# A change to a kernel

A Trainium2 kernel in raw Bass. Each change is traced through the code before it is run; then its result is given, and at the end why.

## The inputs

The reference program's inputs, by name, type and shape:

~~~text
x: float32 [16, 112, 112, 96]
L0_conv_qkv_w: float32 [96, 288]
L0_conv_qkv_b: float32 [288]
L0_conv_proj_w: float32 [96, 96]
L0_conv_proj_b: float32 [96]
L0_conv_rel_bias: float32 [169, 3]
L0_conv_ln1_g: float32 [96]
L0_conv_ln1_b: float32 [96]
L0_conv_ln2_g: float32 [96]
L0_conv_ln2_b: float32 [96]
L0_conv_fc1_w: float32 [96, 384]
L0_conv_fc1_b: float32 [384]
L0_conv_fc2_w: float32 [384, 96]
L0_conv_fc2_b: float32 [96]
L1_conv_dw_kernel: float32 [3, 3, 1, 96]
L1_conv_dw_bias: float32 [96]
L1_conv_pw_kernel: float32 [1, 1, 96, 96]
L1_conv_pw_bias: float32 [96]
L1_conv_gamma: float32 [96]
L1_conv_beta: float32 [96]
L1_conv_moving_mean: float32 [96]
L1_conv_moving_var: float32 [96]
~~~

## The kernel

This version passes the check below. Parts that the changes do not touch are left out, as marked.

~~~python
from contextlib import ExitStack
import numpy as np
import concourse.bass as bass
from concourse import mybir
ALU = mybir.AluOpType
ACT = mybir.ActivationFunctionType
F32 = mybir.dt.float32
AX_X = mybir.AxisListType.X
WS, SHIFT = 7, 3
NT = WS * WS
HW, C, HEADS = 112, 96, 3
HD = C // HEADS
NWIN = HW // WS
TOK = WS * HW
PT_ = WS * NWIN
HALF = TOK // 2
HID = 4 * C
MC = HID // 128
PAIRS = NWIN // 2
PAIR = 64 + NT
SLOTS = HEADS * PAIRS
QUADS = PAIRS // 2
HALVES = ((0, 4), (4, 3))
SCALE = float(HD) ** -0.5
LN_EPS, BN_EPS = 1e-4, 1e-3
MASKED = -100.0
MAP_W = HW + 2
AREA = 10
AREAS = 5
TOP_ROWS, LOW_ROWS = 5, 2
ACT_NORM = HALVES[0][1]
BIAS_LOADS = NT + 1
UNROLL = 4
def swin_conv_kernel(nc, x, qkv_w, qkv_b, proj_w, proj_b, rel_bias_rt, ln1_g, ln1_b, ln2_g, ln2_b,
                     fc1_w, fc1_b, fc2_w, fc2_b, dw_kernel, dw_bias, pw_kernel, pw_bias, gamma, beta,
                     moving_mean, moving_var, eye, rolled_eye, mask, head_blocks, out):
    B = x.shape[0]
    NS = B * NWIN
    x_chunks = x.rearrange("b h (c j) f -> (b h c) (j f)", j=WS)
    out_rows = out.rearrange("b h w f -> (b h) w f")
    def nth(strip, tiles, tile):
        if strip > NS - 1:
            return tiles * NS
        return tiles * strip + tile + 1
    def wait(eng, sem, count):
        if count <= 0:
            return
        eng.wait_ge(sem, count)
    def has(strip):
        return 0 <= strip < NS
    def steps(eng, step, first=-2):
        for t in range(first, NS + 4):
            step(t, t % UNROLL)
    def area_of_strip(s):
        image, k = divmod(s, NWIN)
        if k == 0:
            return (3 + image % 2) * AREA
        return (2 if k == NWIN - 1 else k % 2) * AREA
    def area_below_strip(s):
        image, k = divmod(s, NWIN)
        return area_of_strip(image * NWIN + (k + 1) % NWIN)
    with ExitStack() as ctx:
        def sb(name, *shape):
            return ctx.enter_context(nc.sbuf_tensor(name, list(shape), F32))
        def sem(name):
            return ctx.enter_context(nc.semaphore(name))
        ident = sb("ident", 128, 128)
        roll = sb("roll", PT_, PT_)
# ... lines 69 to 71 left out
        w1 = sb("w1", C, HID)
        w2 = sb("w2", 128, MC, C)
        wpw = sb("wpw", C + 1, C)
        taps = sb("taps", C, 9)
        cols = sb("cols", C, 8)
# ... lines 77 to 80 left out
        x_in = sb("x_in", PT_, 4, WS, C)
        xn = sb("xn", PT_, WS, C)
        x1 = sb("x1", PT_, WS, C)
        x1n = sb("x1n", PT_, WS, C)
        o_tile = sb("o_tile", HW, 2, WS, C)
# ... lines 86 to 90 left out
        probT = sb("probT", PAIR, HEADS, QUADS, PAIR)
        attnT = sb("attnT", C + 1, NT, NWIN)
        x1T = sb("x1T", C, TOK)
        hT = sb("hT", 128, MC, TOK)
        acc = sb("acc", C + 1, 2, WS, HW)
        ymap = sb("ymap", C, AREAS * AREA, MAP_W)
# ... lines 97 to 99 left out
        ln = [{name: sb(f"{name}{i}", PT_, *shape) for name, shape in
               (("stats", (WS, 6)), ("sum", (WS,)), ("diff", (WS,)), ("dev", (WS,)), ("between", (WS,)),
                ("within", (WS,)), ("minus_mean", (WS,)), ("var_eps", (WS,)), ("rstd", (WS,)),
                ("offset", (WS,)))} for i in (1, 2)]
        bank = [ctx.enter_context(nc.psum_tensor(f"bank{i}", [128, 512], F32)) for i in range(8)]
# ... lines 105 to 109 left out
        out_stored = [sem(f"out_stored{i}") for i in range(2)]
        xt_psum, q_psum, k_psum, v_psum = sem("xt_psum"), sem("q_psum"), sem("k_psum"), sem("v_psum")
        s_psum, pt_psum, o_psum, proj_psum = sem("s_psum"), sem("pt_psum"), sem("o_psum"), sem("proj_psum")
        x1t_psum, h_psum, y_psum, yt_psum = sem("x1t_psum"), sem("h_psum"), sem("y_psum"), sem("yt_psum")
        pw_psum = sem("pw_psum")
        xt_ready, q_ready, k_copied, exp_done = sem("xt_ready"), sem("q_ready"), sem("k_copied"), sem("exp_done")
        pt_ready, o_ready, x1t_ready = sem("pt_ready"), sem("o_ready"), sem("x1t_ready")
        h_ready, ymap_ready, out_ready = sem("h_ready"), sem("ymap_ready"), sem("out_ready")
        xn_ready, x1n_ready = sem("xn_ready"), sem("x1n_ready")
        s_biased, max_ready, sum_done, rec_ready = sem("s_biased"), sem("max_ready"), sem("sum_done"), sem("rec_ready")
        v_ready, y_ready, x1_ready = sem("v_ready"), sem("y_ready"), sem("x1_ready")
        stats_done = [sem("stats1_done"), sem("stats2_done")]
        parts_done = [sem("parts1_done"), sem("parts2_done")]
        halves_done = [sem("halves1_done"), sem("halves2_done")]
        ln_ready = [sem("ln1_ready"), sem("ln2_ready")]
        tap_done = sem("tap_done")
# ... lines 126 to 128 left out
        xn_rest, x1n_rest = sem("xn_rest"), sem("x1n_rest")
# ... lines 130 to 185 left out
            def step(t, phase):
                load(t, phase)
                store(t, phase)
# ... lines 189 to 209 left out
        def _(pe):
# ... lines 211 to 226 left out
            def scores(t):
                if not has(t):
                    return
                wait(pe, q_ready, nth(t, 2, 1))
                wait(pe, k_copied, nth(t, 2, 1))
                wait(pe, xt_ready, nth(t + 1, 2, 1))
                wait(pe, y_ready, nth(t - 2, 2, 1))
                wait(pe, pt_ready, nth(t - 1, 3, 0))
                for p in range(PAIRS):
                    for side in range(2):
                        at = slice((2 * p + side) * NT, (2 * p + side + 1) * NT)
                        for h in range(HEADS):
# ... lines 239 to 242 left out
            def queries_keys(t):
                if not has(t + 1):
                    return
                wait(pe, xt_ready, nth(t + 1, 2, 1))
                for u in range(2):
                    wait(pe, pt_ready, nth(t - 1, 3, u + 1))
                    wait(pe, ymap_ready, nth(t - 2, 2, u))
                    pe.matmul(bank[3 + u][0:C, 0:HALF], wqkv[:, 0:C], xT[:, u * HALF:(u + 1) * HALF],
                              start=True, stop=True).then_inc(q_psum, 1)
                for u in range(2):
                    if u == 0:
                        wait(pe, x1_ready, nth(t - 1, 2, 0))
                    else:
                        wait(pe, o_ready, nth(t - 1, 1, 0))
                    pe.matmul(bank[5 + u][0:C, 0:HALF], wqkv[:, C:2 * C], xT[:, u * HALF:(u + 1) * HALF],
                              start=True, stop=True).then_inc(k_psum, 1)
            def values(t, i):
                if not has(t + 1):
                    return
                wait(pe, s_biased, nth(t, 3, i + 1))
                for q in range(2 * i, 2 * i + 2):
                    for side in range(2):
                        for odd in range(2):
                            w = 4 * q + 2 * odd + side
                            at = (2 * (q % 2) + side) * C
                            mm = pe.matmul(bank[1 + i][64 * odd:64 * odd + NT, at:at + C],
                                           xT[:, w * NT:(w + 1) * NT], wqkv[:, 2 * C:], start=True, stop=True)
                mm.then_inc(v_psum, 1)
            def turn_x1(t):
                if not has(t - 1):
                    return
                for i, (js, b) in enumerate(((range(4, 7), 0), (range(0, 4), 7))):
                    if i == 0:
                        wait(pe, x1n_rest, nth(t - 1, 1, 0))
                        wait(pe, s_biased, nth(t, 3, 0))
                    else:
                        wait(pe, x1n_ready, nth(t - 1, 1, 0))
                        wait(pe, x1_ready, nth(t - 1, 2, 1))
                    for a, j in enumerate(js):
                        mm = pe.transpose(bank[b][0:C, a * PT_:(a + 1) * PT_], x1n[:, j, :], ident[0:PT_, 0:PT_])
                    mm.then_inc(x1t_psum, 1)
            def hidden(t, half):
                if not has(t - 1):
                    return
                for i in range(MC * half, MC * (half + 1)):
                    m = i % MC
                    first, n = ((0, 4), (4, 3))[half]
                    if m == 0:
                        wait(pe, x1t_ready, nth(t - 1, 2, 1 - half))
                    if i < 2:
                        wait(pe, k_copied, nth(t + 1, 2, i))
                    elif i == 2:
                        wait(pe, x1t_ready, nth(t - 1, 2, 1))
                    else:
                        wait(pe, h_ready, nth(t - 1, 6, i - 3))
                    pe.matmul(bank[5 + i % 3][:, 0:n * PT_], w1[:, m * 128:(m + 1) * 128],
                              x1T[:, first * PT_:(first + n) * PT_], start=True, stop=True).then_inc(h_psum, 1)
            def second_layer(t):
                if not has(t - 1):
                    return
                for half, (first, n) in enumerate(((0, 4), (4, 3))):
                    wait(pe, h_ready, nth(t - 1, 6, 3 * half + 2))
                    if half == 0:
                        wait(pe, x1t_ready, nth(t - 1, 2, 0))
                    else:
                        wait(pe, v_ready, nth(t + 1, 2, 0))
                        wait(pe, s_biased, nth(t, 3, 1))
                    for a in range(n):
                        j = first + a
                        for m in range(MC):
                            mm = pe.matmul(bank[half][0:PT_, a * C:(a + 1) * C], hT[:, m, j * PT_:(j + 1) * PT_],
                                           w2[:, m, :], start=(m == 0), stop=(m == MC - 1))
                    mm.then_inc(y_psum, 1)
            prob_flat = prob[0:PAIR].rearrange("p a m -> p (a m)")
            def turn_probs(t, h):
                wait(pe, p_ready, nth(t, 3, h))
                if h == 0:
                    wait(pe, v_ready, nth(t + 1, 2, 1))
                else:
                    wait(pe, q_ready, nth(t + 1, 2, h - 1))
                    wait(pe, out_ready, nth(t - 4, 2, h - 1))
                for q in range(QUADS):
                    mm = pe.transpose(bank[2 + h][0:PAIR, q * PAIR:(q + 1) * PAIR],
                                      prob_flat[:, (h * PAIRS + 2 * q) * 64:][:, 0:PAIR],
                                      ident[0:PAIR, 0:PAIR])
                mm.then_inc(pt_psum, 1)
# ... lines 329 to 340 left out
                                           probT[rows, h, q, 64 * side:64 * side + NT], start=True, stop=True)
                if h == HEADS - 1:
                    mm.then_inc(o_psum, 1)
            def turn_x(t, i):
                if not has(t + 2):
                    return
                wait(pe, xn_ready, nth(t + 2, 1, 0))
                wait(pe, xn_rest, nth(t + 2, 1, 0))
                js, perm, b = ((range(3, 7), ident[0:PT_, 0:PT_], 7), (range(0, 3), roll[:], 0))[i]
                if i == 0:
                    wait(pe, h_ready, nth(t - 1, 6, 5))
                else:
                    wait(pe, y_ready, nth(t - 1, 2, 0))
                for a, j in enumerate(js):
                    mm = pe.transpose(bank[b][0:C, a * PT_:(a + 1) * PT_], xn[:, j, :], perm)
                mm.then_inc(xt_psum, 1)
            def pointwise(t, phase):
                if not has(t - 4):
                    return
                wait(pe, tap_done, nth(t - 4, 9, 8))
                for i, ((first, n), b) in enumerate(zip(HALVES, (3, 4))):
                    wait(pe, q_ready, nth(t + 1, 2, i))
                    wait(pe, ymap_ready, nth(t - 2, 2, 1))
                    wait(pe, out_ready, nth(t - 5, 2, i))
                    for a in range(n):
                        mm = pe.matmul(bank[b][0:HW, a * C:(a + 1) * C], acc[:, phase % 2, first + a, :], wpw[:],
                                       start=True, stop=True)
                    mm.then_inc(pw_psum, 1)
            def turn_y(t):
                if not has(t - 1):
                    return
                for i, (first, n, b) in enumerate(((0, 4, 3), (4, 3, 4))):
                    wait(pe, y_ready, nth(t - 1, 2, i))
                    wait(pe, pt_ready, nth(t, 3, i + 1))
                    wait(pe, out_ready, nth(t - 4, 2, i))
                    for a in range(n):
                        mm = pe.transpose(bank[b][0:C, a * PT_:(a + 1) * PT_], x1[:, first + a, :],
                                          ident[0:PT_, 0:PT_])
                    mm.then_inc(yt_psum, 1)
            def project(t):
                if not has(t):
                    return
                wait(pe, o_ready, nth(t, 1, 0))
                for i, (first, n, b) in enumerate(((0, 4, 5), (4, 3, 7))):
                    if i == 1:
                        wait(pe, xt_ready, nth(t + 2, 2, 0))
                    for a in range(n):
                        j = first + a
                        col = j - SHIFT if j >= SHIFT else j - SHIFT + WS
                        mm = pe.matmul(bank[b][0:PT_, a * C:(a + 1) * C],
                                       attnT[:, col * WS:(col + 1) * WS, :], wproj[:],
                                       start=True, stop=True)
                    mm.then_inc(proj_psum, 1)
            def step(t, phase):
                scores(t)
                queries_keys(t)
                values(t, 0)
                turn_x1(t)
                values(t, 1)
                hidden(t, 0)
                hidden(t, 1)
                pointwise(t, phase)
                second_layer(t)
                turn_x(t, 0)
                if has(t):
                    for h in range(HEADS):
                        turn_probs(t, h)
                turn_x(t, 1)
                if has(t):
                    for h in range(HEADS):
                        weigh_values(t, phase, h)
                turn_y(t)
                project(t)
            steps(pe, step)
        @block.scalar
        def _(act):
# ... lines 417 to 433 left out
            def keys(t, u):
                if not has(t + 1):
                    return
                wait(act, s_psum, nth(t, 1, 0))
                wait(act, k_psum, nth(t + 1, 2, u))
                act.activation(kT[:, u * HALF:(u + 1) * HALF], bank[5 + u][0:C, 0:HALF], ACT.Identity,
                               bias=bqkv[:, 1:2]).then_inc(k_copied, 1)
            def outputs(t, phase):
                if not has(t - 4):
                    return
                slot = phase % 2
                wait(act, out_stored[slot], 32 * ((t - 4) // 2))
                for i, ((first, n), b) in enumerate(zip(HALVES, (3, 4))):
                    wait(act, pw_psum, nth(t - 4, 2, i))
                    act.copy(o_tile[:, slot, first:first + n],
                             bank[b][0:HW, 0:n * C].rearrange("p (r f) -> p r f", r=n)).then_inc(out_ready, 1)
            def normalise(which, s, dst, src, ready):
                b = ln[which]
                wait(act, scale_ready[which], nth(s, 1, 0))
                for j in range(ACT_NORM):
                    last = act.activation(dst[:, j], src[:, j], ACT.Identity, bias=b["offset"][:, j:j + 1],
                                          scale=b["rstd"][:, j:j + 1])
                last.then_inc(ready, 1)
            def x1_turned(t):
                if not has(t - 1):
                    return
                wait(act, h_psum, nth(t - 2, 6, 5))
                for i, (first, n, b) in enumerate(((4, 3, 0), (0, 4, 7))):
                    wait(act, x1t_psum, nth(t - 1, 2, i))
                    act.copy(x1T[:, first * PT_:(first + n) * PT_], bank[b][0:C, 0:n * PT_]).then_inc(x1t_ready, 1)
            def gelus(t):
                if not has(t - 1):
                    return
                act.activation(table_load[:, 1:2], table_load[:, 0:1], ACT.Gelu_apprx_tanh)
                wait(act, y_psum, nth(t - 2, 2, 1))
                for i in range(2 * MC):
                    half, m = i // MC, i % MC
                    first, n = ((0, 4), (4, 3))[half]
                    wait(act, h_psum, nth(t - 1, 6, i))
                    act.activation(hT[:, m, first * PT_:(first + n) * PT_], bank[5 + i % 3][:, 0:n * PT_],
                                   ACT.Gelu_apprx_tanh, bias=bfc1[:, m:m + 1]).then_inc(h_ready, 1)
            def probs_turned(t, h):
                if not has(t):
                    return
                wait(act, o_psum, nth(t - 1, 1, 0))
                wait(act, pt_psum, nth(t, 3, h))
                act.copy(probT[:, h].rearrange("p q n -> p (q n)"), bank[2 + h][0:PAIR, 0:QUADS * PAIR])\
                    .then_inc(pt_ready, 1)
            def attention_out(t):
                if not has(t):
                    return
                wait(act, proj_psum, nth(t - 1, 2, 1))
                wait(act, o_psum, nth(t, 1, 0))
                far = (WS - SHIFT) * WS
                slots = attnT[0:C].rearrange("p n (q o s) -> p o q s n", q=QUADS, o=2)
                outs = [bank[5 + odd][0:C, 0:PAIRS * NT].rearrange("p (q s n) -> p q s n", q=QUADS, s=2)
                        for odd in range(2)]
                for odd in range(2):
                    act.copy(slots[:, odd, :, :, 0:far], outs[odd][:, :, :, 0:far])
                shifted_slots = attnT[0:C].rearrange("p n (q k) -> p q k n", q=QUADS)
                act.copy(shifted_slots[:, :, 1:3, far:], outs[0][:, :, :, far:])
                act.copy(shifted_slots[:, :, 3, far:], outs[1][:, :, 0, far:])
                act.copy(shifted_slots[:, 1:QUADS, 0, far:], outs[1][:, 0:QUADS - 1, 1, far:])
                act.copy(shifted_slots[:, 0, 0, far:], outs[1][:, QUADS - 1, 1, far:]).then_inc(o_ready, 1)
            def x_turned(t, i):
                if not has(t + 2):
                    return
                first, n, b = ((0, 4, 7), (4, 3, 0))[i]
                wait(act, v_psum, nth(t + 1, 2, 1))
                wait(act, xt_psum, nth(t + 2, 2, i))
                src = bank[b][0:C, 0:n * PT_].rearrange("p (n w) -> p n w", w=NWIN)
                dst = xT[:].rearrange("p (w n) -> p n w", w=NWIN)[:, first * WS:(first + n) * WS, :]
                act.copy(dst, src).then_inc(xt_ready, 1)
            def into_map(t, phase):
                if not has(t - 1):
                    return
                s = t - 1
                wait(act, tap_done, nth(t - 3, 9, 8))
                area = area_of_strip(s)
                if s % NWIN == NWIN - 1:
                    parts = [(0, 4, area + 2), (4, 3, area + 7)]
                else:
                    parts = [(0, 7, area + 2)]
                parts.append((5, 2, area_below_strip(s)))
                for i, ((first, n), b) in enumerate(zip(HALVES, (3, 4))):
                    wait(act, yt_psum, nth(s, 2, i))
                    src = bank[b][0:C, 0:n * PT_].rearrange("p (j r c) -> p j r c", j=n, r=WS)
                    for r0, nr, row in parts:
                        dst = ymap[:, row:row + nr, 1:1 + HW].rearrange("p r (c j) -> p j r c", j=WS)
                        last = act.activation(dst[:, first:first + n], src[:, :, r0:r0 + nr, :], ACT.Relu,
                                              bias=cols[:, 4:5])
                    last.then_inc(ymap_ready, 1)
            def step(t, phase):
                queries(t)
                if has(t - 1):
                    wait(act, x1t_psum, nth(t - 2, 2, 1))
                    normalise(1, t - 1, x1n, x1, x1n_ready)
                keys(t, 0)
                x1_turned(t)
                keys(t, 1)
                gelus(t)
                for g in range(3):
                    exps(t, g)
                if has(t + 2):
                    wait(act, xt_psum, nth(t + 1, 2, 1))
                    normalise(0, t + 2, xn, x_in[:, (phase + 2) % UNROLL], xn_ready)
                outputs(t, phase)
                x_turned(t, 0)
                for h in range(HEADS):
                    probs_turned(t, h)
                x_turned(t, 1)
                attention_out(t)
                into_map(t, phase)
            steps(act, step)
        @block.vector
        def _(dve):
            dve.memset(attnT[C:C + 1], 1.0)
            dve.memset(acc[C:C + 1], 1.0)
            dve.memset(ones, 1.0).then_inc(dve_set, 1)
            for b in range(3):
                last = dve.memset(bank[b][:], 0.0)
            last.then_inc(dve_cleared, 1)
            dve.memset(ymap[:], 0.0).then_inc(dve_cleared, 1)
# ... lines 557 to 643 left out
            def values(t, phase, i):
                if not has(t + 1):
                    return
                wait(dve, o_psum, nth(t - 1, 1, 0))
                wait(dve, v_psum, nth(t + 1, 2, i))
                dve.tensor_copy(vw[:, (phase + 1) % 2, 2 * i:2 * i + 2].rearrange("p q s f -> p (q s f)"),
                                bank[1 + i][:, 0:4 * C]).then_inc(v_ready, 1)
            def norm_stats(which, s, src, eps):
                b = ln[which]
                for j in range(WS):
                    last = dve.bn_stats(b["stats"][:, j], src[:, j])
                last.then_inc(stats_done[which], 1)
                st = b["stats"]
                wait(dve, stats_done[which], nth(s, 1, 0))
                dve.tensor_tensor(b["sum"][:], st[:, :, 1], st[:, :, 4], ALU.add)
                dve.tensor_tensor(b["diff"][:], st[:, :, 1], st[:, :, 4], ALU.subtract)
                dve.tensor_tensor(b["dev"][:], st[:, :, 2], st[:, :, 5], ALU.add).then_inc(parts_done[which], 1)
                wait(dve, parts_done[which], nth(s, 1, 0))
                dve.tensor_scalar(b["minus_mean"][:], b["sum"][:], -0.5, None, ALU.mult)
                dve.scalar_tensor_tensor(out=b["between"][:], in0=b["diff"][:], scalar=0.25, in1=b["diff"][:],
                                         op0=ALU.mult, op1=ALU.mult)
                dve.tensor_scalar(b["within"][:], b["dev"][:], 1.0 / C, eps, ALU.mult, ALU.add)\
                    .then_inc(halves_done[which], 1)
                wait(dve, halves_done[which], nth(s, 1, 0))
                dve.tensor_tensor(b["var_eps"][:], b["between"][:], b["within"][:], ALU.add)\
                    .then_inc(ln_ready[which], 1)
# ... lines 670 to 674 left out
                wait(dve, xn_rest, nth(t + 1, 1, 0))
                wait(dve, x_loaded[slot], 32 * ((t + 2) // UNROLL + 1))
                norm_stats(0, t + 2, x_in[:, slot], LN_EPS)
            def add_x1(t):
                if not has(t - 1):
                    return
                wait(dve, x1n_ready, nth(t - 1, 1, 0))
                wait(dve, x1n_rest, nth(t - 1, 1, 0))
                wait(dve, x1_ready, nth(t - 1, 2, 1))
                for i, (first, n) in enumerate(((0, 4), (4, 3))):
                    wait(dve, y_psum, nth(t - 1, 2, i))
                    js = slice(first, first + n)
                    dve.tensor_tensor(x1[:, js], bank[i][0:PT_, 0:n * C].rearrange("p (j f) -> p j f", j=n),
                                      x1[:, js], ALU.add).then_inc(y_ready, 1)
            def add_x(t, phase):
                if not has(t):
                    return
                wait(dve, yt_psum, nth(t - 1, 2, 1))
                for i, (first, n, b) in enumerate(((0, 4, 5), (4, 3, 7))):
                    wait(dve, proj_psum, nth(t, 2, i))
                    js = slice(first, first + n)
                    dve.tensor_tensor(x1[:, js], bank[b][0:PT_, 0:n * C].rearrange("p (j f) -> p j f", j=n),
                                      x_in[:, phase, js], ALU.add).then_inc(x1_ready, 1)
                wait(dve, x1_ready, nth(t, 2, 1))
                norm_stats(1, t, x1, LN_EPS)
            def step(t, phase):
# ... lines 701 to 710 left out
                if t == -1:
                    build_table()
                tap(t, phase, 3)
                tap(t, phase, 4)
                for g in range(3):
                    add_up(t, g)
                add_x1(t)
                for i in range(5, 9):
                    tap(t, phase, i)
                add_x(t, phase)
            steps(dve, step)
        @block.gpsimd
        def _(pool):
# ... lines 724 to 730 left out
            def shift(t, g):
                if not has(t):
                    return
                at = slice(g * PAIRS, (g + 1) * PAIRS)
                wait(pool, max_ready, nth(t, 3, g))
                p = prob[:, at, 0:NT]
                m = smax[:, at].unsqueeze(2).broadcast_to([128, PAIRS, NT])
                pool.tensor_tensor(p, p, m, ALU.subtract).then_inc(shifted, 1)
            def divide(t, g):
                if not has(t):
                    return
                at = slice(g * PAIRS, (g + 1) * PAIRS)
                wait(pool, rec_ready, nth(t, 3, g))
                p = prob[:, at, 0:NT]
                r = srec[:, at].unsqueeze(2).broadcast_to([128, PAIRS, NT])
                pool.tensor_tensor(p, p, r, ALU.mult).then_inc(p_ready, 1)
            def root(which, s, dst, src, done):
                b = ln[which]
                wait(pool, ln_ready[which], nth(s, 1, 0))
                pool.tensor_tensor(b["rstd"][:], b["var_eps"][:], minus_half[0:PT_], ALU.pow)\
                    .then_inc(rstd_done[which], 1)
                wait(pool, rstd_done[which], nth(s, 1, 0))
                pool.tensor_tensor(b["offset"][:], b["minus_mean"][:], b["rstd"][:], ALU.mult)\
                    .then_inc(scale_ready[which], 1)
                for j in range(ACT_NORM, WS):
                    last = pool.tensor_scalar(dst[:, j], src[:, j], b["minus_mean"][:, j:j + 1],
                                              b["rstd"][:, j:j + 1], ALU.add, ALU.mult)
                last.then_inc(done, 1)
            def step(t, phase):
                if has(t - 1):
                    wait(pool, x1t_psum, nth(t - 2, 2, 1))
                    root(1, t - 1, x1n, x1, x1n_rest)
                shift(t, 0)
                shift(t, 1)
                shift(t, 2)
                if has(t + 2):
                    wait(pool, xt_psum, nth(t + 1, 2, 1))
                    root(0, t + 2, xn, x_in[:, (phase + 2) % UNROLL], xn_rest)
                for g in range(3):
                    divide(t, g)
            steps(pool, step)
_F = "float32"
_BLOCK = "L0_conv_"
_CONV = "L1_conv_"
_INS = ([_BLOCK + n for n in ("qkv_w", "qkv_b", "proj_w", "proj_b", "rel_bias", "ln1_g", "ln1_b", "ln2_g", "ln2_b",
# ... lines 776 to 784 left out
    col, row = np.arange(NT) // WS, np.arange(NT) % WS
# ... lines 786 to 796 left out
    first, second = slice(0, NT), slice(64, 64 + NT)
# ... lines 798 to 802 left out
def kernel(**inputs):
# ... lines 804 to 807 left out
    def give(name, a):
        a = np.ascontiguousarray(a)
        arrays[name] = a
        args.append(nc.dram_tensor(name, a.shape, mybir.dt.from_np(a.dtype), kind="ExternalInput").ap())
# ... lines 812 to 827 left out
    args.append(nc.dram_tensor("out_0", shape, F32, kind="ExternalOutput").ap())
# ... lines 829 to 832 left out
~~~

## The check

Each version is built for the chip and then run in the instruction-level simulator with its race detector on. The run must end, and the outputs must be finite and agree with the reference within bounds. A version can fail by a data race, a semaphore race, a deadlock, NaN or inf, wrong values, a read of memory that it has not written, or a refusal by the build. The simulator fills memory that was never written with NaN and refuses most reads of bytes that still belong to an earlier tile. The race detector takes semaphore waits and drains, with what follows from them, as order. Queue order serves between TensorE's matmuls and transposes, except in the row-tile case below; on another engine it does not order a compute instruction's write after an earlier compute instruction's read, whatever the distance. It also counts as data races, when nothing orders them, two engines on one PSUM bank and 32-partition quadrant, reads included; two matmuls from different row tiles of one tiling mode into one bank and quadrant; and two Pool instructions in which different Q7 cores both read or both write the same 16 partitions, the cores being counted from each operand's start partition. A wait on an engine's compute instruction covers its earlier compute instructions. Most reads of SBUF or PSUM bytes last written under another tensor's name are refused, padding included.

## Change 1, to the kernel above

~~~diff
--- before.py
+++ after.py
@@ -26,7 +26,7 @@
 MASKED = -100.0
 MAP_W = HW + 2
 AREA = 10
-AREAS = 5
+AREAS = 6
 TOP_ROWS, LOW_ROWS = 5, 2
 ACT_NORM = HALVES[0][1]
 BIAS_LOADS = NT + 1
@@ -54,8 +54,8 @@
     def area_of_strip(s):
         image, k = divmod(s, NWIN)
         if k == 0:
-            return (3 + image % 2) * AREA
-        return (2 if k == NWIN - 1 else k % 2) * AREA
+            return (4 + image % 2) * AREA
+        return (3 if k == NWIN - 1 else k % 3) * AREA
     def area_below_strip(s):
         image, k = divmod(s, NWIN)
         return area_of_strip(image * NWIN + (k + 1) % NWIN)
@@ -110,14 +110,14 @@
         out_stored = [sem(f"out_stored{i}") for i in range(2)]
         xt_psum, q_psum, k_psum, v_psum = sem("xt_psum"), sem("q_psum"), sem("k_psum"), sem("v_psum")
         s_psum, pt_psum, o_psum, proj_psum = sem("s_psum"), sem("pt_psum"), sem("o_psum"), sem("proj_psum")
-        x1t_psum, h_psum, y_psum, yt_psum = sem("x1t_psum"), sem("h_psum"), sem("y_psum"), sem("yt_psum")
+        x1t_psum, h_psum, y_psum = sem("x1t_psum"), sem("h_psum"), sem("y_psum")
         pw_psum = sem("pw_psum")
         xt_ready, q_ready, k_copied, exp_done = sem("xt_ready"), sem("q_ready"), sem("k_copied"), sem("exp_done")
         pt_ready, o_ready, x1t_ready = sem("pt_ready"), sem("o_ready"), sem("x1t_ready")
         h_ready, ymap_ready, out_ready = sem("h_ready"), sem("ymap_ready"), sem("out_ready")
         xn_ready, x1n_ready = sem("xn_ready"), sem("x1n_ready")
         s_biased, max_ready, sum_done, rec_ready = sem("s_biased"), sem("max_ready"), sem("sum_done"), sem("rec_ready")
-        v_ready, y_ready, x1_ready = sem("v_ready"), sem("y_ready"), sem("x1_ready")
+        v_ready, x1_ready = sem("v_ready"), sem("x1_ready")
         stats_done = [sem("stats1_done"), sem("stats2_done")]
         parts_done = [sem("parts1_done"), sem("parts2_done")]
         halves_done = [sem("halves1_done"), sem("halves2_done")]
@@ -229,9 +229,9 @@
                     return
                 wait(pe, q_ready, nth(t, 2, 1))
                 wait(pe, k_copied, nth(t, 2, 1))
-                wait(pe, xt_ready, nth(t + 1, 2, 1))
-                wait(pe, y_ready, nth(t - 2, 2, 1))
                 wait(pe, pt_ready, nth(t - 1, 3, 0))
+                wait(pe, ymap_ready, nth(t - 2, 2, 0))
+                wait(pe, out_ready, nth(t - 5, 2, 1))
                 for p in range(PAIRS):
                     for side in range(2):
                         at = slice((2 * p + side) * NT, (2 * p + side + 1) * NT)
@@ -245,39 +245,35 @@
                     return
                 wait(pe, xt_ready, nth(t + 1, 2, 1))
                 for u in range(2):
-                    wait(pe, pt_ready, nth(t - 1, 3, u + 1))
-                    wait(pe, ymap_ready, nth(t - 2, 2, u))
                     pe.matmul(bank[3 + u][0:C, 0:HALF], wqkv[:, 0:C], xT[:, u * HALF:(u + 1) * HALF],
                               start=True, stop=True).then_inc(q_psum, 1)
                 for u in range(2):
-                    if u == 0:
-                        wait(pe, x1_ready, nth(t - 1, 2, 0))
-                    else:
-                        wait(pe, o_ready, nth(t - 1, 1, 0))
+                    wait(pe, x1_ready, nth(t - 1, 2, u))
                     pe.matmul(bank[5 + u][0:C, 0:HALF], wqkv[:, C:2 * C], xT[:, u * HALF:(u + 1) * HALF],
                               start=True, stop=True).then_inc(k_psum, 1)
             def values(t, i):
                 if not has(t + 1):
                     return
-                wait(pe, s_biased, nth(t, 3, i + 1))
+                if i == 0:
+                    wait(pe, ymap_ready, nth(t - 2, 2, 1))
+                else:
+                    wait(pe, q_ready, nth(t + 1, 2, 0))
                 for q in range(2 * i, 2 * i + 2):
                     for side in range(2):
                         for odd in range(2):
                             w = 4 * q + 2 * odd + side
                             at = (2 * (q % 2) + side) * C
-                            mm = pe.matmul(bank[1 + i][64 * odd:64 * odd + NT, at:at + C],
+                            mm = pe.matmul(bank[(7, 3)[i]][64 * odd:64 * odd + NT, at:at + C],
                                            xT[:, w * NT:(w + 1) * NT], wqkv[:, 2 * C:], start=True, stop=True)
                 mm.then_inc(v_psum, 1)
             def turn_x1(t):
                 if not has(t - 1):
                     return
-                for i, (js, b) in enumerate(((range(4, 7), 0), (range(0, 4), 7))):
-                    if i == 0:
-                        wait(pe, x1n_rest, nth(t - 1, 1, 0))
-                        wait(pe, s_biased, nth(t, 3, 0))
-                    else:
+                wait(pe, x1n_rest, nth(t - 1, 1, 0))
+                for i, (js, b) in enumerate(((range(4, 7), 0), (range(0, 4), 1))):
+                    if i == 1:
                         wait(pe, x1n_ready, nth(t - 1, 1, 0))
-                        wait(pe, x1_ready, nth(t - 1, 2, 1))
+                    wait(pe, s_biased, nth(t, 3, i))
                     for a, j in enumerate(js):
                         mm = pe.transpose(bank[b][0:C, a * PT_:(a + 1) * PT_], x1n[:, j, :], ident[0:PT_, 0:PT_])
                     mm.then_inc(x1t_psum, 1)
@@ -292,37 +288,41 @@
                     if i < 2:
                         wait(pe, k_copied, nth(t + 1, 2, i))
                     elif i == 2:
-                        wait(pe, x1t_ready, nth(t - 1, 2, 1))
+                        wait(pe, x1t_ready, nth(t - 1, 2, 0))
                     else:
                         wait(pe, h_ready, nth(t - 1, 6, i - 3))
-                    pe.matmul(bank[5 + i % 3][:, 0:n * PT_], w1[:, m * 128:(m + 1) * 128],
+                    pe.matmul(bank[(5, 6, 0)[m]][:, 0:n * PT_], w1[:, m * 128:(m + 1) * 128],
                               x1T[:, first * PT_:(first + n) * PT_], start=True, stop=True).then_inc(h_psum, 1)
-            def second_layer(t):
+            def second_layer(t, half):
                 if not has(t - 1):
                     return
-                for half, (first, n) in enumerate(((0, 4), (4, 3))):
-                    wait(pe, h_ready, nth(t - 1, 6, 3 * half + 2))
-                    if half == 0:
-                        wait(pe, x1t_ready, nth(t - 1, 2, 0))
-                    else:
-                        wait(pe, v_ready, nth(t + 1, 2, 0))
-                        wait(pe, s_biased, nth(t, 3, 1))
-                    for a in range(n):
-                        j = first + a
-                        for m in range(MC):
-                            mm = pe.matmul(bank[half][0:PT_, a * C:(a + 1) * C], hT[:, m, j * PT_:(j + 1) * PT_],
-                                           w2[:, m, :], start=(m == 0), stop=(m == MC - 1))
-                    mm.then_inc(y_psum, 1)
+                first, n = ((0, 4), (4, 3))[half]
+                b = (1, 7)[half]
+                if half == 0:
+                    wait(pe, x1t_ready, nth(t - 1, 2, 1))
+                    wait(pe, x1_ready, nth(t - 1, 2, 1))
+                else:
+                    wait(pe, v_ready, nth(t + 1, 2, 0))
+                for a in range(n):
+                    pe.matmul(bank[b][0:C, a * PT_:(a + 1) * PT_], x1[:, first + a, :], ident[0:PT_, 0:PT_],
+                              is_transpose=True, start=(a == 0), stop=False)
+                for m in range(MC):
+                    wait(pe, h_ready, nth(t - 1, 6, 3 * half + m))
+                    mm = pe.matmul(bank[b][0:C, 0:n * PT_], w2[:, m, :], hT[:, m, first * PT_:(first + n) * PT_],
+                                   start=False, stop=(m == MC - 1))
+                mm.then_inc(y_psum, 1)
             prob_flat = prob[0:PAIR].rearrange("p a m -> p (a m)")
             def turn_probs(t, h):
                 wait(pe, p_ready, nth(t, 3, h))
                 if h == 0:
+                    wait(pe, h_ready, nth(t - 1, 6, 5))
+                elif h == 1:
                     wait(pe, v_ready, nth(t + 1, 2, 1))
                 else:
-                    wait(pe, q_ready, nth(t + 1, 2, h - 1))
-                    wait(pe, out_ready, nth(t - 4, 2, h - 1))
+                    wait(pe, out_ready, nth(t - 4, 2, 0))
+                    wait(pe, q_ready, nth(t + 1, 2, 1))
                 for q in range(QUADS):
-                    mm = pe.transpose(bank[2 + h][0:PAIR, q * PAIR:(q + 1) * PAIR],
+                    mm = pe.transpose(bank[(0, 3, 4)[h]][0:PAIR, q * PAIR:(q + 1) * PAIR],
                                       prob_flat[:, (h * PAIRS + 2 * q) * 64:][:, 0:PAIR],
                                       ident[0:PAIR, 0:PAIR])
                 mm.then_inc(pt_psum, 1)
@@ -341,49 +341,37 @@
                                            probT[rows, h, q, 64 * side:64 * side + NT], start=True, stop=True)
                 if h == HEADS - 1:
                     mm.then_inc(o_psum, 1)
-            def turn_x(t, i):
+            def turn_x(t):
                 if not has(t + 2):
                     return
                 wait(pe, xn_ready, nth(t + 2, 1, 0))
                 wait(pe, xn_rest, nth(t + 2, 1, 0))
-                js, perm, b = ((range(3, 7), ident[0:PT_, 0:PT_], 7), (range(0, 3), roll[:], 0))[i]
+                for i, (js, perm, b) in enumerate(((range(3, 7), ident[0:PT_, 0:PT_], 3), (range(0, 3), roll[:], 4))):
+                    wait(pe, pt_ready, nth(t, 3, i + 1))
+                    wait(pe, q_ready, nth(t + 1, 2, i))
+                    wait(pe, v_ready, nth(t + 1, 2, 1))
+                    wait(pe, out_ready, nth(t - 4, 2, 0))
+                    for a, j in enumerate(js):
+                        mm = pe.transpose(bank[b][0:C, a * PT_:(a + 1) * PT_], xn[:, j, :], perm)
+                    mm.then_inc(xt_psum, 1)
+            def pointwise(t, phase, i):
+                if not has(t - 4):
+                    return
+                first, n = HALVES[i]
                 if i == 0:
-                    wait(pe, h_ready, nth(t - 1, 6, 5))
+                    wait(pe, tap_done, nth(t - 4, 9, 8))
+                    wait(pe, q_ready, nth(t + 1, 2, 1))
                 else:
-                    wait(pe, y_ready, nth(t - 1, 2, 0))
-                for a, j in enumerate(js):
-                    mm = pe.transpose(bank[b][0:C, a * PT_:(a + 1) * PT_], xn[:, j, :], perm)
-                mm.then_inc(xt_psum, 1)
-            def pointwise(t, phase):
-                if not has(t - 4):
-                    return
-                wait(pe, tap_done, nth(t - 4, 9, 8))
-                for i, ((first, n), b) in enumerate(zip(HALVES, (3, 4))):
-                    wait(pe, q_ready, nth(t + 1, 2, i))
-                    wait(pe, ymap_ready, nth(t - 2, 2, 1))
-                    wait(pe, out_ready, nth(t - 5, 2, i))
-                    for a in range(n):
-                        mm = pe.matmul(bank[b][0:HW, a * C:(a + 1) * C], acc[:, phase % 2, first + a, :], wpw[:],
-                                       start=True, stop=True)
-                    mm.then_inc(pw_psum, 1)
-            def turn_y(t):
-                if not has(t - 1):
-                    return
-                for i, (first, n, b) in enumerate(((0, 4, 3), (4, 3, 4))):
-                    wait(pe, y_ready, nth(t - 1, 2, i))
-                    wait(pe, pt_ready, nth(t, 3, i + 1))
-                    wait(pe, out_ready, nth(t - 4, 2, i))
-                    for a in range(n):
-                        mm = pe.transpose(bank[b][0:C, a * PT_:(a + 1) * PT_], x1[:, first + a, :],
-                                          ident[0:PT_, 0:PT_])
-                    mm.then_inc(yt_psum, 1)
+                    wait(pe, s_biased, nth(t, 3, 2))
+                for a in range(n):
+                    mm = pe.matmul(bank[(4, 2)[i]][0:HW, a * C:(a + 1) * C], acc[:, phase % 2, first + a, :], wpw[:],
+                                   start=True, stop=True)
+                mm.then_inc(pw_psum, 1)
             def project(t):
                 if not has(t):
                     return
                 wait(pe, o_ready, nth(t, 1, 0))
-                for i, (first, n, b) in enumerate(((0, 4, 5), (4, 3, 7))):
-                    if i == 1:
-                        wait(pe, xt_ready, nth(t + 2, 2, 0))
+                for i, (first, n, b) in enumerate(((0, 4, 5), (4, 3, 6))):
                     for a in range(n):
                         j = first + a
                         col = j - SHIFT if j >= SHIFT else j - SHIFT + WS
@@ -395,21 +383,20 @@
                 scores(t)
                 queries_keys(t)
                 values(t, 0)
+                values(t, 1)
                 turn_x1(t)
-                values(t, 1)
+                pointwise(t, phase, 0)
                 hidden(t, 0)
                 hidden(t, 1)
-                pointwise(t, phase)
-                second_layer(t)
-                turn_x(t, 0)
+                second_layer(t, 0)
+                second_layer(t, 1)
                 if has(t):
                     for h in range(HEADS):
                         turn_probs(t, h)
-                turn_x(t, 1)
-                if has(t):
                     for h in range(HEADS):
                         weigh_values(t, phase, h)
-                turn_y(t)
+                turn_x(t)
+                pointwise(t, phase, 1)
                 project(t)
             steps(pe, step)
         @block.scalar
@@ -438,15 +425,16 @@
                 wait(act, k_psum, nth(t + 1, 2, u))
                 act.activation(kT[:, u * HALF:(u + 1) * HALF], bank[5 + u][0:C, 0:HALF], ACT.Identity,
                                bias=bqkv[:, 1:2]).then_inc(k_copied, 1)
-            def outputs(t, phase):
+            def outputs(t, phase, i):
                 if not has(t - 4):
                     return
                 slot = phase % 2
-                wait(act, out_stored[slot], 32 * ((t - 4) // 2))
-                for i, ((first, n), b) in enumerate(zip(HALVES, (3, 4))):
-                    wait(act, pw_psum, nth(t - 4, 2, i))
-                    act.copy(o_tile[:, slot, first:first + n],
-                             bank[b][0:HW, 0:n * C].rearrange("p (r f) -> p r f", r=n)).then_inc(out_ready, 1)
+                first, n = HALVES[i]
+                if i == 0:
+                    wait(act, out_stored[slot], 32 * ((t - 4) // 2))
+                wait(act, pw_psum, nth(t - 4, 2, i))
+                act.copy(o_tile[:, slot, first:first + n],
+                         bank[(4, 2)[i]][0:HW, 0:n * C].rearrange("p (r f) -> p r f", r=n)).then_inc(out_ready, 1)
             def normalise(which, s, dst, src, ready):
                 b = ln[which]
                 wait(act, scale_ready[which], nth(s, 1, 0))
@@ -458,7 +446,7 @@
                 if not has(t - 1):
                     return
                 wait(act, h_psum, nth(t - 2, 6, 5))
-                for i, (first, n, b) in enumerate(((4, 3, 0), (0, 4, 7))):
+                for i, (first, n, b) in enumerate(((4, 3, 0), (0, 4, 1))):
                     wait(act, x1t_psum, nth(t - 1, 2, i))
                     act.copy(x1T[:, first * PT_:(first + n) * PT_], bank[b][0:C, 0:n * PT_]).then_inc(x1t_ready, 1)
             def gelus(t):
@@ -470,14 +458,14 @@
                     half, m = i // MC, i % MC
                     first, n = ((0, 4), (4, 3))[half]
                     wait(act, h_psum, nth(t - 1, 6, i))
-                    act.activation(hT[:, m, first * PT_:(first + n) * PT_], bank[5 + i % 3][:, 0:n * PT_],
+                    act.activation(hT[:, m, first * PT_:(first + n) * PT_], bank[(5, 6, 0)[m]][:, 0:n * PT_],
                                    ACT.Gelu_apprx_tanh, bias=bfc1[:, m:m + 1]).then_inc(h_ready, 1)
             def probs_turned(t, h):
                 if not has(t):
                     return
                 wait(act, o_psum, nth(t - 1, 1, 0))
                 wait(act, pt_psum, nth(t, 3, h))
-                act.copy(probT[:, h].rearrange("p q n -> p (q n)"), bank[2 + h][0:PAIR, 0:QUADS * PAIR])\
+                act.copy(probT[:, h].rearrange("p q n -> p (q n)"), bank[(0, 3, 4)[h]][0:PAIR, 0:QUADS * PAIR])\
                     .then_inc(pt_ready, 1)
             def attention_out(t):
                 if not has(t):
@@ -498,59 +486,62 @@
             def x_turned(t, i):
                 if not has(t + 2):
                     return
-                first, n, b = ((0, 4, 7), (4, 3, 0))[i]
+                first, n, b = ((0, 4, 3), (4, 3, 4))[i]
                 wait(act, v_psum, nth(t + 1, 2, 1))
                 wait(act, xt_psum, nth(t + 2, 2, i))
                 src = bank[b][0:C, 0:n * PT_].rearrange("p (n w) -> p n w", w=NWIN)
                 dst = xT[:].rearrange("p (w n) -> p n w", w=NWIN)[:, first * WS:(first + n) * WS, :]
                 act.copy(dst, src).then_inc(xt_ready, 1)
-            def into_map(t, phase):
+            def into_map(t, half):
                 if not has(t - 1):
                     return
                 s = t - 1
-                wait(act, tap_done, nth(t - 3, 9, 8))
+                first, n = ((0, 4), (4, 3))[half]
+                if half == 0:
+                    wait(act, tap_done, nth(t - 4, 9, 8))
                 area = area_of_strip(s)
                 if s % NWIN == NWIN - 1:
                     parts = [(0, 4, area + 2), (4, 3, area + 7)]
                 else:
                     parts = [(0, 7, area + 2)]
                 parts.append((5, 2, area_below_strip(s)))
-                for i, ((first, n), b) in enumerate(zip(HALVES, (3, 4))):
-                    wait(act, yt_psum, nth(s, 2, i))
-                    src = bank[b][0:C, 0:n * PT_].rearrange("p (j r c) -> p j r c", j=n, r=WS)
-                    for r0, nr, row in parts:
-                        dst = ymap[:, row:row + nr, 1:1 + HW].rearrange("p r (c j) -> p j r c", j=WS)
-                        last = act.activation(dst[:, first:first + n], src[:, :, r0:r0 + nr, :], ACT.Relu,
-                                              bias=cols[:, 4:5])
-                    last.then_inc(ymap_ready, 1)
+                wait(act, y_psum, nth(s, 2, half))
+                src = bank[(1, 7)[half]][0:C, 0:n * PT_].rearrange("p (j r c) -> p j r c", j=n, r=WS)
+                for r0, nr, row in parts:
+                    dst = ymap[:, row:row + nr, 1:1 + HW].rearrange("p r (c j) -> p j r c", j=WS)
+                    last = act.activation(dst[:, first:first + n], src[:, :, r0:r0 + nr, :], ACT.Relu,
+                                          bias=cols[:, 4:5])
+                last.then_inc(ymap_ready, 1)
             def step(t, phase):
                 queries(t)
+                keys(t, 0)
+                keys(t, 1)
                 if has(t - 1):
                     wait(act, x1t_psum, nth(t - 2, 2, 1))
                     normalise(1, t - 1, x1n, x1, x1n_ready)
-                keys(t, 0)
                 x1_turned(t)
-                keys(t, 1)
+                outputs(t, phase, 0)
                 gelus(t)
                 for g in range(3):
                     exps(t, g)
                 if has(t + 2):
                     wait(act, xt_psum, nth(t + 1, 2, 1))
                     normalise(0, t + 2, xn, x_in[:, (phase + 2) % UNROLL], xn_ready)
-                outputs(t, phase)
-                x_turned(t, 0)
+                into_map(t, 0)
                 for h in range(HEADS):
                     probs_turned(t, h)
+                into_map(t, 1)
+                attention_out(t)
+                outputs(t, phase, 1)
+                x_turned(t, 0)
                 x_turned(t, 1)
-                attention_out(t)
-                into_map(t, phase)
             steps(act, step)
         @block.vector
         def _(dve):
             dve.memset(attnT[C:C + 1], 1.0)
             dve.memset(acc[C:C + 1], 1.0)
             dve.memset(ones, 1.0).then_inc(dve_set, 1)
-            for b in range(3):
+            for b in (0, 1, 2, 3, 7):
                 last = dve.memset(bank[b][:], 0.0)
             last.then_inc(dve_cleared, 1)
             dve.memset(ymap[:], 0.0).then_inc(dve_cleared, 1)
@@ -647,7 +638,7 @@
                 wait(dve, o_psum, nth(t - 1, 1, 0))
                 wait(dve, v_psum, nth(t + 1, 2, i))
                 dve.tensor_copy(vw[:, (phase + 1) % 2, 2 * i:2 * i + 2].rearrange("p q s f -> p (q s f)"),
-                                bank[1 + i][:, 0:4 * C]).then_inc(v_ready, 1)
+                                bank[(7, 3)[i]][:, 0:4 * C]).then_inc(v_ready, 1)
             def norm_stats(which, s, src, eps):
                 b = ln[which]
                 for j in range(WS):
@@ -675,22 +666,13 @@
                 wait(dve, xn_rest, nth(t + 1, 1, 0))
                 wait(dve, x_loaded[slot], 32 * ((t + 2) // UNROLL + 1))
                 norm_stats(0, t + 2, x_in[:, slot], LN_EPS)
-            def add_x1(t):
-                if not has(t - 1):
-                    return
+            def add_x(t, phase):
+                if not has(t):
+                    return
+                wait(dve, y_psum, nth(t - 1, 2, 1))
                 wait(dve, x1n_ready, nth(t - 1, 1, 0))
                 wait(dve, x1n_rest, nth(t - 1, 1, 0))
-                wait(dve, x1_ready, nth(t - 1, 2, 1))
-                for i, (first, n) in enumerate(((0, 4), (4, 3))):
-                    wait(dve, y_psum, nth(t - 1, 2, i))
-                    js = slice(first, first + n)
-                    dve.tensor_tensor(x1[:, js], bank[i][0:PT_, 0:n * C].rearrange("p (j f) -> p j f", j=n),
-                                      x1[:, js], ALU.add).then_inc(y_ready, 1)
-            def add_x(t, phase):
-                if not has(t):
-                    return
-                wait(dve, yt_psum, nth(t - 1, 2, 1))
-                for i, (first, n, b) in enumerate(((0, 4, 5), (4, 3, 7))):
+                for i, (first, n, b) in enumerate(((0, 4, 5), (4, 3, 6))):
                     wait(dve, proj_psum, nth(t, 2, i))
                     js = slice(first, first + n)
                     dve.tensor_tensor(x1[:, js], bank[b][0:PT_, 0:n * C].rearrange("p (j f) -> p j f", j=n),
@@ -711,11 +693,9 @@
                 if t == -1:
                     build_table()
                 tap(t, phase, 3)
-                tap(t, phase, 4)
                 for g in range(3):
                     add_up(t, g)
-                add_x1(t)
-                for i in range(5, 9):
+                for i in range(4, 9):
                     tap(t, phase, i)
                 add_x(t, phase)
             steps(dve, step)
@@ -744,7 +724,7 @@
                 p = prob[:, at, 0:NT]
                 r = srec[:, at].unsqueeze(2).broadcast_to([128, PAIRS, NT])
                 pool.tensor_tensor(p, p, r, ALU.mult).then_inc(p_ready, 1)
-            def root(which, s, dst, src, done):
+            def root(which, s):
                 b = ln[which]
                 wait(pool, ln_ready[which], nth(s, 1, 0))
                 pool.tensor_tensor(b["rstd"][:], b["var_eps"][:], minus_half[0:PT_], ALU.pow)\
@@ -752,22 +732,26 @@
                 wait(pool, rstd_done[which], nth(s, 1, 0))
                 pool.tensor_tensor(b["offset"][:], b["minus_mean"][:], b["rstd"][:], ALU.mult)\
                     .then_inc(scale_ready[which], 1)
+            def rest(which, dst, src, done):
+                b = ln[which]
                 for j in range(ACT_NORM, WS):
                     last = pool.tensor_scalar(dst[:, j], src[:, j], b["minus_mean"][:, j:j + 1],
                                               b["rstd"][:, j:j + 1], ALU.add, ALU.mult)
                 last.then_inc(done, 1)
             def step(t, phase):
                 if has(t - 1):
+                    root(1, t - 1)
                     wait(pool, x1t_psum, nth(t - 2, 2, 1))
-                    root(1, t - 1, x1n, x1, x1n_rest)
-                shift(t, 0)
-                shift(t, 1)
-                shift(t, 2)
+                    rest(1, x1n, x1, x1n_rest)
+                for g in range(3):
+                    shift(t, g)
+                if has(t + 2):
+                    root(0, t + 2)
+                for g in range(3):
+                    divide(t, g)
                 if has(t + 2):
                     wait(pool, xt_psum, nth(t + 1, 2, 1))
-                    root(0, t + 2, xn, x_in[:, (phase + 2) % UNROLL], xn_rest)
-                for g in range(3):
-                    divide(t, g)
+                    rest(0, xn, x_in[:, (phase + 2) % UNROLL], xn_rest)
             steps(pool, step)
 _F = "float32"
 _BLOCK = "L0_conv_"
~~~

### Trace

1. Hunks in diff order.
- `AREAS` goes 5 to 6; strip areas rotate `k % 3`, last strip area 3, first strip area 4 or 5 (`ymap`).
- Semaphores `yt_psum` and `y_ready` go.
- `scores` waits change: `pt_ready` stays, `ymap_ready` and `out_ready(t-5)` come in.
- `queries_keys` drops waits on banks 3/4; keys (banks 5/6) wait on `x1_ready`.
- `values` moves from banks 1/2 to 7/3. `turn_x1` uses banks 0/1. `hidden` uses 5, 6, 0.
- `second_layer` accumulates a transpose of `x1` plus the MLP, transposed, in banks 1/7.
- `turn_probs` uses 0, 3, 4. `turn_x` uses 3/4 and runs late.
- `pointwise` splits: bank 4 early, bank 2 late, with new waits. `turn_y` goes. `project` uses 5/6.
- ACT: `outputs` and `into_map` split, reordered. DVE: memsets of banks 0, 1, 2, 3, 7; `add_x1` goes; taps regrouped. Pool: `root` splits into `root` and `rest`.

2. Sizes: NWIN = 16, PT_ = 112, so four blocks are 448 fp32 columns, inside one bank of 512. `ymap` grows by 10 × 114 × 4 = 4560 bytes per partition. The total cannot be formed, since declarations are left out.

3. Do three rotating areas survive the weaker wait `tap_done, nth(t - 4, 9, 8)`? `into_map` at step t writes area(t-1) and the top rows of `area_below_strip(t-1)`, which is area(t) within an image. The names `area_below_strip`, `TOP_ROWS`, `LOW_ROWS` suggest that tap index p consumes strip p+1's area; `tap` itself is partly left out. The old code reused area(t-2) after tap index t-3, which matches. The new one reuses area(t-3) after index t-4, which matches too. At s=13, area 2 was strip 11's, consumed at index 10, and t-4 = 10. At s=16, area 1 was strip 13's, index 12, and t-4 = 13. Row 6 of the last strip's area stays zero, since nothing in area 3 writes it.

4. Is the mixed accumulation in `second_layer` sound? The first transpose has `start=(a == 0)`. The bank's bits over partitions 0–95 are cleared; blocks 1 to 3 meet clear bits and overwrite. The Trainium skill's PSUM page says an fp32 transpose does set the bit, so the three `start=False` matmuls add over all 448 columns. Shapes: `w2[:, m, :]` is [128, 96], `hT` [128, 448], output [96, 448]. Column order j·112 agrees on both sides, and the x1 residual is included once. `x1` is protected from overwrite by `wait(dve, y_psum, nth(t - 1, 2, 1))`.

5. Do the padding rows that V evacuation reads hold data? `bank[(7, 3)[i]][:, 0:4 * C]` reads 128 partitions, while matmuls fill 0–48 and 64–112. The memset list now holds 3 and 7. The PE wait on `dve_cleared` is in left-out lines.

6. Banks in a middle step, t=10. Scores: bank 0 released by `pt_ready(9, 0)`, bank 1 by `ymap_ready(8, 0)`, bank 2 by `out_ready(5, 1)`. Queries in 3/4: released by `xt_ready(11, 1)`. Keys 5/6: `x1_ready(9, u)`. V: bank 7 by `ymap_ready(8, 1)`, bank 3 by `q_ready(11, 0)`. `turn_x1` 0/1: `s_biased`. Hidden 5/6: `k_copied`, bank 0: `x1t_ready(9, 0)`. Second layer 1: `x1t_ready(9, 1)`, 7: `v_ready(11, 0)`. Turned probabilities: 0 by `h_ready(9, 5)`, 3 by `v_ready(11, 1)`, 4 by `out_ready(6, 0)`. `turn_x`: `pt_ready(10, 1)` and `pt_ready(10, 2)`. Every handover here has a wait.

7. Does the steady state block? PE's early pointwise needs `tap_done(t-4, 8)`, raised by DVE in step t-1. ACT's `outputs(t, phase, 0)` stands before `gelus`, and PE's `pointwise(t, phase, 0)` stands before `hidden`. Late outputs follow `attention_out`, whose `o_psum` precedes the late pointwise on PE. Pool's `root(0, t + 2)` needs only DVE statistics, and its `rest` needs `xt_psum(t+1)` from the previous step. No cycle appears in the printed lines.

8. Now the last trips, where `scores`, `queries_keys` and `turn_probs` return early or are skipped. Steps run to t = NS+3, and `pointwise` still runs for strips up to NS-1. The removed line was `wait(pe, out_ready, nth(t - 5, 2, i))`. What replaces it for bank 2? Half 1 now has `wait(pe, s_biased, nth(t, 3, 2))`. In the steady state that leads back through `scores(t)`, which waited on `out_ready(t-5, 1)`. At t=NS+1 `scores` returns at `if not has(t)`, and `nth` saturates to 3·NS, already reached in step NS-1.

9. With NS = 16: at t=16 PE writes bank 2 for strip 12 and ACT reads it in `outputs(16, ·, 1)`, raising `out_ready` to 26. At t=17 PE runs only `pointwise`, as `has(16)` is false for hidden and second layer. Its waits are `tap_done(13, 8)`, `q_ready` = 32 and `s_biased` = 48. Then it writes bank 2, partitions 0–111, for strip 13. Neither saturated wait covers ACT's read for strip 12.

10. Could another path carry the order? In step 16 the last ACT signals that PE needs are `h_ready(15, ·)`; ACT issues `gelus` before `outputs(t, phase, 1)`, so they do not cover it. `tap_done(13, 8)` comes from DVE. The waits inside `tap` are left out, but its data needs are `ymap_ready` and the release of `acc` by PE's pointwise; even the last `ymap_ready`, from `into_map(16, 1)`, is issued on ACT before the late output copy. Nothing printed on DVE waits on `out_ready`.

11. The same question for bank 4. At t=17 the previous reader, `outputs(16, ·, 0)`, precedes the `gelus` of step 16, so `h_ready(15, ·)` covers it. At t=18 the reader is `outputs(17, ·, 0)` for strip 13; `gelus` returns early in step 17, and PE waits only on `tap_done(14, 8)` and saturated `q_ready`. PE's write is unordered with ACT's read here as well, and again at t=19. Larger NS gives the same tail.

12. Other tail banks: at t=NS, banks 1 and 7 were last read by `into_map` in step NS-1, before `attention_out`, and `project(NS-1)` waited on `o_ready`. Banks 5/6 were read by `add_x`, and `turn_x1` waits on normalised `x1n`, which follows. Both close.

13. Weighing: the mathematics and the middle of the pipeline appear sound, and no cycle is found. The drain steps lose the release of bank 2 at t=NS+1, and of bank 4 at t=NS+2. A PE write after an ACT read of the same bank and quadrants with no semaphore path is missing order on every schedule. A detector that follows waits should report this even if the copy finishes in time. The only reservation is the left-out waits in `tap`. The forecast is a data race on PSUM.

Verdict before the run: it fails with a data race (chance of passing: 7 in 100).

### Result

The version failed with a data race.

~~~text
PsumBankConflict: PSUM bank conflict (core 0): Activation READ(bank2) and the earlier PE WRITE(bank2) both use PSUM bank 2, partitions 0-31, and nothing orders them: the earlier instruction is PE instruction #44795 and engine Activation is only synchronized with PE instructions through #44788.
Prior Instruction I-61016 :  PE Matmult out=[dt.float32@bank2_set+192:[[512, 112], [1, 96]]] in=[dt.float32@wpw_set:[[96, 97], [1, 96]], dt.float32@acc_set+1456:[[1568, 97], [1, 112]]] start_tensor_calc=True stop_tensor_calc=True tile_size=(128, 128) tile_position=(0, 0)  update:S[pw_psum]++1
Current Instruction I-82288 : ACT TensorCopy wait:S[pw_psum]>=506 out=[dt.float32@o_tile_set+384:[[1344, 112], [1, 288]]] in=[dt.float32@bank2_set:[[512, 112], [1, 288]]]  update:S[out_ready]++1
~~~

## Trying a fix

Step 9, with 256 for its 16: `pw_psum` 506 is strip 252, half 1, at t=256; #44795 reads `acc` offset 1456, slot 1 row 6, so strip 253 at t=257. #44788 plus four plus three matmuls is #44795. Bank 4, step 11, shares the slip.

~~~diff
--- before.py
+++ after.py
@@ -364,4 +364,5 @@
                 else:
                     wait(pe, s_biased, nth(t, 3, 2))
+                wait(pe, out_ready, nth(t - 5, 2, i))
                 for a in range(n):
                     mm = pe.matmul(bank[(4, 2)[i]][0:HW, a * C:(a + 1) * C], acc[:, phase % 2, first + a, :], wpw[:],
~~~

Each half now waits for the previous strip's output copy of its own bank, 4 or 2, also at t=NS+1 to NS+3. ACT issues both copies in step t-1 and neither needs PE's step t, so no cycle arises; strip -1 gives count 0. The other tail banks appear released. The remaining risk is the transposed accumulation in `second_layer`, whose values the stopped run never confirmed, and left-out waits in `tap`. A pass is likely. Chance of passing: 86 in 100.

The patched version passed the check.

The run confirms that with `wait(pe, out_ready, nth(t - 5, 2, i))` the version passes, values of `second_layer` included; it was not run on a chip. This is a cure: while `has(t)` holds, `scores(t)` already waits for that count, so only the drain gains order. Bank 4's half was not tested alone. "strip -1 gives count 0" is true for half 1 only; half 0 gives -1, also skipped.

## Why change 1 failed

The rule is the check's: two engines on one PSUM bank and quadrant need an order that waits or drains supply, directly or through what follows from them. Before the change, `pointwise` had its own `out_ready` wait, which holds in every step. For bank 2 its substitute, the `s_biased` wait, worked only through `scores(t)`.

A chip is exposed too: the Trainium skill's PSUM page says same-bank overlap of two engines raises `PSUM_COLLISION` and spoils reads, and an early write replaces the earlier strip's sums. Harm on a chip was not run.

The trace in hindsight. The forecast was right. Steps 8 and 9 decided it. Step 9's example used NS = 16 (`out_ready` 26); the message fits NS = 256, with the same tail.

Steps 3 and 7 rested on guesses about left-out `tap`, step 5 on an unprinted `dve_cleared` wait, and step 10 on `tap`'s unseen waits. The failing run settles step 10's doubt for bank 2: ACT's copy had no order with the later PE write. The pass bears out the values of steps 3 and 4.

Bank 4 in step 11, at t=NS+2 and NS+3, is not named by the message and is likely a second fault. The patched version closes it with the same line at i=0, so no run shows it by itself.

To carry over. When a direct release wait on a PSUM bank is replaced by one that works through another stage, run the drain steps, where that stage returns early and saturated counts are already met.
